# A change to a kernel

A Trainium2 kernel in Tile for eight cores. Each change is traced through the code before it is run; then its result is given, and at the end why.

## The inputs

From the reference program:

~~~python
kernel_name = 'mk_flamingo_gated_d1_seqx_r4_6cda47'
~~~

The reference program's inputs, by name, type and shape, before any split over the cores:

~~~text
x: bfloat16 [16, 256, 512]
ctx_2048: bfloat16 [16, 256, 512]
g_xattn: bfloat16 [1]
g_ffn: bfloat16 [1]
L0_xattn_time_decay: bfloat16 [512]
L0_xattn_time_first: bfloat16 [512]
L0_ffn_gate_w: bfloat16 [8, 512]
L0_ffn_wd: bfloat16 [8, 128, 512]
L0_ffn_bd: bfloat16 [8, 128]
L0_ffn_wu: bfloat16 [8, 512, 128]
L0_ffn_bu: bfloat16 [8, 512]
L0_ffn_ws_d: bfloat16 [128, 512]
L0_ffn_bs_d: bfloat16 [128]
L0_ffn_ws_u: bfloat16 [512, 128]
L0_ffn_bs_u: bfloat16 [512]
~~~

## The kernel

This version passes the check below.

~~~python
from contextlib import ExitStack
from concourse import mybir
from concourse.replica_groups import get_cc_xor_peer_info
BF = mybir.dt.bfloat16
F32 = mybir.dt.float32
ET = mybir.EngineType
ALU = mybir.AluOpType
ACT = mybir.ActivationFunctionType
AX = mybir.AxisListType
SHARD = ("core_a", "core_b", "hbm")
GROUPS = [list(range(8))]
LIFT = 30.0
def input_shard_spec():
    return {
        "x": (SHARD, None, None),
        "ctx_2048": (SHARD, None, None),
        "L0_ffn_wd": (SHARD, None, None),
        "L0_ffn_wu": (SHARD, None, None),
    }
def kernel(tc, ins, outs):
    nc = tc.nc
    V, S, P, T = nc.vector, nc.scalar, nc.gpsimd, nc.tensor
    out = outs[0]
    with (
        tc.sbuf_pool(name="const", bufs=1) as cp,
        tc.sbuf_pool(name="work", bufs=2) as wp,
        tc.psum_pool(name="ps", bufs=1) as pp,
    ):
        x_tok = cp.tile([128, 2, 2, 512], BF, name="x_tok")
        v_tok = cp.tile([128, 2, 2, 512], BF, name="v_tok")
        xr = ins["x"].rearrange("b (j p) c -> p b j c", p=128)
        vr = ins["ctx_2048"].rearrange("b (j p) c -> p b j c", p=128)
        sm = cp.tile([17, 128], BF, name="sm")
        gate8 = cp.tile([8, 512], BF, name="gate8")
        wd_n = cp.tile([128, 2, 512], BF, name="wd_n")
        wu_n = cp.tile([128, 2, 4, 128], BF, name="wu_n")
        brow = cp.tile([9, 512], BF, name="brow")
        gbc = cp.tile([128, 2], BF, name="gbc")
        r4 = lambda a: a.rearrange("(a p) -> a p", p=128)
        nc.sync.dma_start(out=x_tok[:, 0], in_=xr[:, 0])
        nc.scalar.dma_start(out=sm[0:4, :], in_=r4(ins["L0_xattn_time_first"]))
        nc.sync.dma_start(out=v_tok[:, 0], in_=vr[:, 0])
        nc.scalar.dma_start(out=sm[4:8, :], in_=r4(ins["L0_xattn_time_decay"]))
        nc.sync.dma_start(out=x_tok[:, 1], in_=xr[:, 1])
        nc.scalar.dma_start(out=gbc[:, 0:1], in_=ins["g_xattn"][:].partition_broadcast(128))
        nc.scalar.dma_start(out=gbc[:, 1:2], in_=ins["g_ffn"][:].partition_broadcast(128))
        nc.sync.dma_start(out=wd_n[:, 0], in_=ins["L0_ffn_wd"][0])
        nc.sync.dma_start(out=wu_n[:, 0], in_=ins["L0_ffn_wu"][0].rearrange("(a p) b -> p a b", p=128))
        nc.sync.dma_start(out=gate8[:], in_=ins["L0_ffn_gate_w"][:])
        nc.sync.dma_start(out=wd_n[:, 1], in_=ins["L0_ffn_ws_d"][:])
        nc.sync.dma_start(out=v_tok[:, 1], in_=vr[:, 1])
        nc.sync.dma_start(out=wu_n[:, 1], in_=ins["L0_ffn_ws_u"].rearrange("(a p) b -> p a b", p=128))
        nc.sync.dma_start(out=sm[8:16, :], in_=ins["L0_ffn_bd"][:])
        nc.sync.dma_start(out=sm[16:17, :], in_=r4(ins["L0_ffn_bs_d"]))
        nc.sync.dma_start(out=brow[0:8, :], in_=ins["L0_ffn_bu"][:])
        nc.sync.dma_start(out=brow[8:9, :], in_=ins["L0_ffn_bs_u"].rearrange("(a p) -> a p", a=1))
        epsc = cp.tile([128, 1], F32, name="epsc")
        identf = cp.tile([128, 128], F32, name="identf")
        identb = cp.tile([128, 128], BF, name="identb")
        onesb = cp.tile([128, 128], BF, name="onesb")
        onec = cp.tile([128, 1], F32, name="onec")
        tg = cp.tile([128, 2], F32, name="tg")
        c12 = cp.tile([128, 2, 4], F32, name="c12")
        wdec = cp.tile([128, 4], F32, name="wdec")
        st = cp.tile([128, 4, 6], F32, name="st")
        mv = cp.tile([128, 4, 2], F32, name="mv")
        rs1 = cp.tile([128, 4], F32, name="rs1")
        nm1 = cp.tile([128, 4], F32, name="nm1")
        o_t = cp.tile([128, 4, 512], BF, name="o_t")
        gath = cp.tile([128, 4, 8, 512], BF, name="gath")
        k_tok = cp.tile([128, 2, 2, 512], BF, name="k_tok")
        wsum = cp.tile([128, 2], F32, name="wsum")
        wjunk = cp.tile([128, 512], BF, name="wjunk")
        sjunk = cp.tile([128, 512], BF, name="sjunk")
        negm = cp.tile([128, 4], F32, name="negm")
        mhalf = cp.tile([128, 2], F32, name="mhalf")
        gT_b = cp.tile([128, 4, 8], BF, name="gT_b")
        wd_c = cp.tile([128, 2, 512], BF, name="wd_c")
        wmine = cp.tile([128, 2, 512], BF, name="wmine")
        wsh = cp.tile([128, 2, 512], BF, name="wsh")
        wall = cp.tile([128, 8, 1024], BF, name="wall")
        ngs = cp.tile([128, 8], F32, name="ngs")
        bdT = cp.tile([128, 9], F32, name="bdT")
        eu = cp.tile([128, 4], F32, name="eu")
        tgh = cp.tile([128, 1], F32, name="tgh")
        tt, qq = [], []
        for b in range(2):
            sh = dict(EE=([128, 2, 4, 256], BF), vT=([128, 4, 256], BF), EV=([128, 2, 4, 256], BF),
                      Aa=([128, 4, 257], F32), Bb=([128, 4, 257], F32), M=([128, 4], F32), b12=([128, 2, 4], F32))
            tt.append({n: cp.tile(shape, dt, name=n + str(b)) for n, (shape, dt) in sh.items()})
        for q in range(4):
            sh = dict(num=([128, 4, 128], F32), den=([128, 4, 128], F32), x1T=([128, 4, 128], F32),
                      x1b=([128, 4, 128], BF), x1l=([128, 4, 128], BF), hT=([128, 4, 128], BF), st2=([128, 6], F32),
                      mv2=([128, 2], F32), vv=([128, 1], F32), r2=([128, 1], F32), rbc=([128, 128], BF),
                      lg=([128, 8], F32), top=([128, 8], F32), dd=([128, 8], F32), mk=([128, 8], F32),
                      hs=([128, 1], F32), comb=([128, 9], BF), combT=([9, 128], BF))
            qq.append({n: cp.tile(shape, dt, name=n + "q" + str(q)) for n, (shape, dt) in sh.items()})
        def ln1_stats(b, j):
            V.bn_stats(st[:, 2 * b + j, :], x_tok[:, b, j, :])
        def ln1_aggr(b):
            sl = slice(2 * b, 2 * b + 2)
            for j in range(2):
                V.bn_aggr(mv[:, 2 * b + j, :], st[:, 2 * b + j, :])
            S.activation(rs1[:, sl], mv[:, sl, 1], ACT.Ln, bias=epsc[:])
            S.activation(rs1[:, sl], rs1[:, sl], ACT.Exp, scale=-0.5)
            P.tensor_scalar(negm[:, sl], mv[:, sl, 0], -1.0, 0.0, ALU.mult, ALU.add)
        def ln1_k(b, j):
            i = 2 * b + j
            if b == 0:
                V.tensor_scalar(k_tok[:, b, j, :], x_tok[:, b, j, :], mv[:, i, 0:1], rs1[:, i:i + 1],
                                ALU.subtract, ALU.mult)
            else:
                P.tensor_tensor(nm1[:, i:i + 1], negm[:, i:i + 1], rs1[:, i:i + 1], ALU.mult)
                P.tensor_scalar(k_tok[:, b, j, :], x_tok[:, b, j, :], rs1[:, i:i + 1], nm1[:, i:i + 1],
                                ALU.mult, ALU.add)
        def tr(src, b, h, name, tag="tr", bufs=3):
            ps = pp.tile([128, 2, 256], F32, name=name, tag=tag, bufs=bufs)
            for c2 in range(2):
                ct = 2 * h + c2
                for j in range(2):
                    T.matmul(ps[:, c2, j * 128:(j + 1) * 128], src[:, b, j, ct * 128:(ct + 1) * 128], identb[:],
                             start=True, stop=True)
            return ps
        def st_kt(b, h):
            tt[b]["kT", h] = tr(k_tok, b, h, "kT")
        def st_max(b, h):
            t, cs = tt[b], slice(2 * h, 2 * h + 2)
            V.tensor_reduce(t["M"][:, cs], t["kT", h][:], AX.X, ALU.max)
            V.tensor_tensor(t["b12"][:, :, cs], c12[:, :, cs],
                            t["M"][:, cs].unsqueeze(1).to_broadcast([128, 2, 2]), ALU.subtract)
        def st_exp(b, h, a, c2):
            t, ct = tt[b], 2 * h + c2
            S.activation(t["EE"][:, a, ct, :], t["kT", h][:, c2, :], ACT.Exp, bias=t["b12"][:, a, ct:ct + 1])
        def st_eu(b, ct):
            P.tensor_scalar(tt[b]["EE"][:, 1, ct, :], tt[b]["EE"][:, 0, ct, :], eu[:, ct:ct + 1], 0.0,
                            ALU.mult, ALU.add)
        def st_pv(b, h):
            tt[b]["pv", h] = tr(v_tok, b, h, "pv", "down", 2)
        def st_vT(b, h):
            S.activation(tt[b]["vT"][:, 2 * h:2 * h + 2, :], tt[b]["pv", h][:], ACT.Copy, scale=tg[:, 0:1])
        wb = lambda ct: wdec[:, ct:ct + 1].to_broadcast([128, 256])
        def js(q):
            return slice((q % 2) * 128, (q % 2) * 128 + 128)
        def scan(buf, src, q, cts):
            t, j = tt[q // 2], q % 2
            for ct in cts:
                init = 0.0 if j == 0 else t[buf][:, ct, 128:129]
                V.tensor_tensor_scan(t[buf][:, ct, 1 + 128 * j:129 + 128 * j],
                                     wdec[:, ct:ct + 1].to_broadcast([128, 128]), src[:, ct, js(q)], init,
                                     ALU.mult, ALU.add)
        def st_scanB(q, cts=range(4)):
            scan("Bb", tt[q // 2]["EE"][:, 0], q, cts)
        def st_denadd(q, h):
            t, cs = tt[q // 2], slice(2 * h, 2 * h + 2)
            if q % 2 == 0:
                P.tensor_copy(t["Bb"][:, cs, 0:1], t["EE"][:, 0, cs, 0:1])
            P.tensor_tensor(qq[q]["den"][:, cs], t["Bb"][:, cs, js(q)], t["EE"][:, 1, cs, js(q)], ALU.add)
        def st_EV(q, a, eng):
            t = tt[q // 2]
            eng.tensor_tensor(t["EV"][:, a, :, js(q)], t["EE"][:, a, :, js(q)], t["vT"][:, :, js(q)], ALU.mult)
        def st_scanA(q, cts=range(4)):
            scan("Aa", tt[q // 2]["EV"][:, 0], q, cts)
        def st_numadd(q, eng=P):
            t = tt[q // 2]
            if q % 2 == 0:
                P.tensor_copy(t["Aa"][:, :, 0:1], t["EV"][:, 0, :, 0:1])
            eng.tensor_tensor(qq[q]["num"][:], t["Aa"][:, :, js(q)], t["EV"][:, 1, :, js(q)], ALU.add)
        def st_den(q, split=False):
            dens = [qq[q]["den"][:, 2 * h:2 * h + 2] for h in range(2)] if split else [qq[q]["den"][:]]
            for den in dens:
                S.activation(den, den, ACT.Ln)
            for den in dens:
                S.activation(den, den, ACT.Exp, scale=-1.0)
        def st_px(q):
            ps = pp.tile([128, 4, 128], F32, name="px", tag="tr", bufs=3)
            for ct in range(4):
                T.matmul(ps[:, ct, :], x_tok[:, q // 2, q % 2, ct * 128:(ct + 1) * 128], identb[:],
                         start=True, stop=True)
            qq[q]["px"] = ps
        def st_y(q, eng=P):
            t = qq[q]
            eng.tensor_tensor(t["num"][:], t["num"][:], t["den"][:], ALU.mult)
        def st_x1(q):
            t = qq[q]
            V.tensor_tensor(t["x1T"][:], t["num"][:], t["px"][:], ALU.add)
        def st_x1b(q):
            P.tensor_copy(qq[q]["x1b"][:], qq[q]["x1T"][:])
        def st_x1l(q):
            P.tensor_tensor(qq[q]["x1l"][:], qq[q]["x1T"][:], qq[q]["x1b"][:], ALU.subtract)
        def st_wc(s):
            S.activation(wjunk[:], wd_n[:, s], ACT.Identity, scale=-1.0 / 512, accum_out=wsum[:, s:s + 1])
            P.tensor_scalar(wd_c[:, s], wd_n[:, s], 1.0, wsum[:, s:s + 1], ALU.mult, ALU.add)
        def st_wt(s):
            pw = pp.tile([128, 2, 512], BF, name="pw", tag="acc", bufs=2)
            for ct in range(4):
                T.transpose(pw[:, 1, ct * 128:(ct + 1) * 128], wu_n[:, s, ct], identb[:])
            for ct in range(4):
                T.transpose(pw[:, 0, ct * 128:(ct + 1) * 128], wd_c[:, s, ct * 128:(ct + 1) * 128], identb[:])
            return pw
        def st_gate1():
            ps_g = pp.tile([128, 4, 8], F32, name="ps_g", tag="small", bufs=1)
            for ct in range(4):
                T.matmul(ps_g[:, ct, :], gate8[:, ct * 128:(ct + 1) * 128], identb[:8, :8], start=True, stop=True)
            S.copy(gT_b[:], ps_g[:])
        def st_gate2():
            ps_m = pp.tile([128, 8], F32, name="ps_m", tag="small", bufs=1)
            for ct in range(4):
                T.matmul(ps_m[:], onesb[:], gT_b[:, ct, :], start=(ct == 0), stop=(ct == 3))
            S.activation(ngs[:], ps_m[:], ACT.Copy, scale=-1.0)
        def st_bdT():
            ps_b = pp.tile([128, 9], F32, name="ps_b", tag="small", bufs=1)
            T.matmul(ps_b[:], sm[:], identb[:17, 8:17], start=True, stop=True)
            S.copy(bdT[:], ps_b[:])
        def r_logits(q):
            t = qq[q]
            t["ps_t"] = pp.tile([128, 8], F32, name="ps_t", tag="small", bufs=1)
            for ct in range(4):
                T.matmul(t["ps_t"][:], t["x1b"][:, ct, :], gT_b[:, ct, :], start=(ct == 0), stop=False)
            for ct in range(4):
                T.matmul(t["ps_t"][:], t["x1l"][:, ct, :], gT_b[:, ct, :], start=False, stop=(ct == 3))
        def r_tok(q):
            t = qq[q]
            t["ps_x"] = pp.tile([128, 512], BF, name="ps_x", tag="tr", bufs=3)
            for ct in range(4):
                T.transpose(t["ps_x"][:, ct * 128:(ct + 1) * 128], t["x1b"][:, ct, :], identb[:])
        def r_bn(q):
            t = qq[q]
            V.bn_stats(t["st2"][:], t["ps_x"][:])
            V.bn_aggr(t["mv2"][:], t["st2"][:])
        def r_pow(q):
            t = qq[q]
            P.tensor_scalar(t["vv"][:], t["mv2"][:, 1:2], 1e-5, 1.0, ALU.add, ALU.mult)
            P.tensor_tensor(t["r2"][:], t["vv"][:], mhalf[:, 0:1], ALU.pow)
        def r_top(q, k):
            t = qq[q]
            if k == 0:
                V.scalar_tensor_tensor(t["lg"][:], ngs[:], t["mv2"][:, 0:1], t["ps_t"][:], ALU.mult, ALU.add)
            elif k == 1:
                V.max(t["top"][:], t["lg"][:])
            elif k == 2:
                V.tensor_scalar(t["hs"][:], t["top"][:, 0:1], t["top"][:, 1:2], -0.5, ALU.add, ALU.mult)
                V.tensor_scalar(t["mk"][:], t["lg"][:], t["top"][:, 1:2], tgh[:], ALU.is_ge, ALU.mult)
            else:
                V.tensor_scalar(t["dd"][:], t["lg"][:], t["hs"][:], None, ALU.add)
        def r_topall(q):
            for k in range(4):
                r_top(q, k)
        def r_rbc(q):
            t = qq[q]
            ps_r = pp.tile([128, 128], F32, name="ps_r", tag="tr", bufs=3)
            T.matmul(ps_r[:], t["r2"][:].to_broadcast([128, 128]), identf[:], start=True, stop=True)
            S.copy(t["rbc"][:], ps_r[:])
        def r_h(q):
            t = qq[q]
            V.tensor_tensor(t["hT"][:], t["x1b"][:], t["rbc"][:].unsqueeze(1).to_broadcast([128, 4, 128]), ALU.mult)
        def r_comb(q):
            t = qq[q]
            S.activation(t["dd"][:], t["dd"][:], ACT.Tanh, scale=t["r2"][:])
            V.scalar_tensor_tensor(t["comb"][:, 0:8], t["dd"][:], 1.0, t["mk"][:], ALU.add, ALU.mult)
        def r_combT(q):
            t = qq[q]
            ps_c = pp.tile([9, 128], F32, name="ps_c", tag="small", bufs=1)
            T.matmul(ps_c[:], t["comb"][:], identb[:], start=True, stop=True)
            S.copy(t["combT"][:], ps_c[:])
        def w_down(e, ct):
            t = wall[:, e, :] if e < 8 else wsh[:].rearrange("p a f -> p (a f)")
            return t[:, ct * 128:(ct + 1) * 128]
        def w_up(e):
            return wall[:, e, 512:1024] if e < 8 else wsh[:, 1, :]
        GRP = [[0, 1, 2, 3], [4, 5, 6], [7, 8]]
        def f_res(q):
            t = qq[q]
            t["acc"] = pp.tile([128, 512], F32, name="acc", tag="acc", bufs=2)
            for ct in range(4):
                T.matmul(t["acc"][:, ct * 128:(ct + 1) * 128], t["x1b"][:, ct, :], identb[:],
                         start=(ct == 0), stop=False, skip_group_check=True)
        def f_bias(q):
            t = qq[q]
            T.matmul(t["acc"][:], t["combT"][:], brow[:], start=False, stop=False, skip_group_check=True)
        def f_down(q, g):
            t, es = qq[q], GRP[g]
            pd = pp.tile([128, 4, 128], F32, name="pd", tag="down", bufs=2)
            for i, e in enumerate(es):
                for ct in range(4):
                    T.matmul(pd[:, i, :], w_down(e, ct), t["hT"][:, ct, :], start=(ct == 0), stop=(ct == 3))
            t["g", g] = wp.tile([128, 4, 128], BF, name="g", bufs=3)
            for i, e in enumerate(es):
                S.activation(t["g", g][:, i, :], pd[:, i, :], ACT.Gelu, bias=bdT[:, e:e + 1])
        def f_pc(q, g):
            t = qq[q]
            t["pc", g] = pp.tile([128, 4, 128], F32, name="pc", tag="tr", bufs=3)
            for i, e in enumerate(GRP[g]):
                T.matmul(t["pc", g][:, i, :], t["comb"][:, e:e + 1].to_broadcast([128, 128]), identb[:],
                         start=True, stop=True)
        def f_gw(q, g):
            t, n = qq[q], len(GRP[g])
            t["gw", g] = wp.tile([128, 4, 128], BF, name="gw", bufs=3)
            V.tensor_tensor(t["gw", g][:, :n], t["g", g][:, :n], t["pc", g][:, :n], ALU.mult)
        def f_up(q, g):
            t = qq[q]
            for i, e in enumerate(GRP[g]):
                T.matmul(t["acc"][:], t["gw", g][:, i, :], w_up(e), start=False,
                         stop=(e == 8), skip_group_check=True)
        def f_out(q):
            S.copy(o_t[:, q, :], qq[q]["acc"][:])
        def f_up_last(q, g):
            t = qq[q]
            for f in range(2):
                fs = slice(256 * f, 256 * f + 256)
                for i, e in enumerate(GRP[g]):
                    T.matmul(t["acc"][:, fs], t["gw", g][:, i, :], w_up(e)[:, fs], start=False,
                             stop=(e == 8), skip_group_check=True)
                if f == 0:
                    S.copy(o_t[:, q, fs], t["acc"][:, fs])
                else:
                    V.tensor_copy(o_t[:, q, fs], t["acc"][:, fs])
        outr = out.rearrange("(r b) (j p) c -> p b j r c", r=8, p=128)
        def gather(q, cc, f0=0, f1=512, si=None):
            ov = outr[:, q // 2, q % 2]
            sem = cc.sems[q if si is None else si]
            for arm in tc.SwitchCoreId([ET.Pool, ET.SP], n=128):
                rank = arm.logical % 8
                if rank != 0:
                    info = get_cc_xor_peer_info(arm.logical, rank)
                    cc.remote_dma(gath[:, q, rank, f0:f1], o_t[:, q, f0:f1], remote_sem=sem, pid=info.peer_pid,
                                  routing_id=info.peer_routing_id, dma_engine_mask=info.peer_dma_mask)
                else:
                    nc.sync.dma_start(out=ov[:, 0, f0:f1], in_=o_t[:, q, f0:f1])
                    cc.wait_entry_barrier(synchronizes=[gath[:, q, 1:8, f0:f1]])
                    tot = sum(bin(get_cc_xor_peer_info(arm.logical ^ r, r).peer_dma_mask).count("1")
                              for r in range(1, 8))
                    cc.wait_inc(sem, tot, acquire=[gath[:, q, 1:8, f0:f1]])
                    nc.sync.dma_start(out=ov[:, 1:8, f0:f1], in_=gath[:, q, 1:8, f0:f1])
        def warm(n):
            pwm = pp.tile([128, 512], F32, name="pwm", tag="down", bufs=2)
            for _ in range(n):
                T.matmul(pwm[:], onesb[:], wm_b[:], start=True, stop=True)
        wm_b = cp.tile([128, 512], BF, name="wm_b")
        with tc.manual_schedule(engines={ET.DVE, ET.Activation, ET.PE, ET.Pool}):
            S.preload_act_table_set("natural_log_exp_and_others")
            block = ExitStack()
            cw = block.enter_context(tc.collective(replica_groups=GROUPS, shared_outs=[wall[:]], sems=1))
            V.memset(epsc[:], 1e-5)
            P.memset(identf[:], 1.0)
            P.affine_select(out=identf[:], in_=identf[:], compare_op=ALU.is_equal, fill=0.0, base=0,
                            pattern=[[-1, 128]], channel_multiplier=1)
            V.memset(onesb[:], 1.0)
            V.memset(wm_b[:], 0.0)
            V.memset(onec[:], 1.0)
            V.memset(mhalf[:], -0.5)
            V.tensor_copy(identb[:], identf[:])
            ln1_stats(0, 0)
            ln1_stats(0, 1)
            ln1_aggr(0)
            ln1_stats(1, 0)
            ps_s = pp.tile([128, 8], F32, name="ps_s", tag="small", bufs=1)
            T.matmul(ps_s[:], sm[0:8, :], identb[:8, :8], start=True, stop=True)
            ln1_k(0, 0)
            V.tensor_scalar(c12[:, 0, :], ps_s[:, 0:4], 70.0, 0.0, ALU.min, ALU.max)
            ln1_k(0, 1)
            V.tensor_scalar(c12[:, 0, :], c12[:, 0, :], -1.0, LIFT, ALU.mult, ALU.add)
            V.tensor_scalar(eu[:], ps_s[:, 0:4], 70.0, None, ALU.min)
            V.tensor_tensor(c12[:, 1, :], eu[:], c12[:, 0, :], ALU.add)
            P.tensor_scalar(tg[:], gbc[:], 20.0, 1.0, ALU.min, ALU.mult)
            st_wc(0)
            S.activation(wdec[:], ps_s[:, 4:8], ACT.Exp)
            S.activation(wdec[:], wdec[:], ACT.Exp, scale=-1.0)
            S.activation(tg[:], tg[:], ACT.Exp, scale=2.0)
            S.activation(tg[:], tg[:], ACT.Ln, bias=onec[:])
            S.activation(tg[:], tg[:], ACT.Exp, scale=-1.0)
            P.tensor_scalar(tg[:], tg[:], -2.0, 1.0, ALU.mult, ALU.add)
            P.tensor_scalar(tgh[:], tg[:, 1:2], 0.5, 0.0, ALU.mult, ALU.add)
            st_kt(0, 0)
            st_kt(0, 1)
            st_pv(0, 0)
            st_pv(0, 1)
            st_max(0, 0)
            st_max(0, 1)
            ln1_stats(1, 1)
            for h in range(2):
                for c2 in range(2):
                    st_exp(0, h, 0, c2)
            ln1_aggr(1)
            for h in range(2):
                for c2 in range(2):
                    st_exp(0, h, 1, c2)
            st_vT(0, 0)
            st_vT(0, 1)
            ln1_k(1, 0)
            ln1_k(1, 1)
            pw0 = st_wt(0)
            S.copy(wmine[:], pw0[:])
            inc = cw.remote_dma_broadcast_einops(
                wall[:], wmine[:].rearrange("p a f -> p (a f)"), remote_sem=cw.sems[0], repeat="R p f -> S p R f")
            cw.wait_inc(cw.sems[0], inc, acquire=[wall[:]])
            block.close()
            st_scanB(0)
            st_scanB(1, [0, 1])
            st_EV(0, 0, V)
            st_EV(0, 1, V)
            st_scanA(0)
            st_denadd(0, 0)
            st_denadd(0, 1)
            st_den(0)
            st_kt(1, 0)
            st_kt(1, 1)
            st_max(1, 0)
            st_max(1, 1)
            st_numadd(0)
            st_y(0)
            st_scanB(1, [2, 3])
            st_denadd(1, 0)
            st_denadd(1, 1)
            st_gate1()
            st_px(0)
            for h in range(2):
                for c2 in range(2):
                    st_exp(1, h, 0, c2)
            st_gate2()
            st_wc(1)
            for h in range(2):
                for c2 in range(2):
                    st_exp(1, h, 1, c2)
            st_scanB(2)
            st_x1(0)
            st_x1b(0)
            st_scanB(3)
            st_den(1)
            st_pv(1, 0)
            st_pv(1, 1)
            pw1 = st_wt(1)
            r_tok(0)
            for q in (2, 3):
                st_denadd(q, 0)
                st_denadd(q, 1)
            st_den(2)
            r_bn(0)
            r_pow(0)
            st_EV(1, 0, V)
            st_EV(1, 1, V)
            st_scanA(1)
            st_x1l(0)
            st_vT(1, 0)
            st_vT(1, 1)
            st_den(3, True)
            r_rbc(0)
            S.preload_act_table_set("gelu_and_others")
            r_h(0)
            f_res(0)
            st_bdT()
            warm(4)
            st_px(1)
            st_numadd(1, V)
            f_down(0, 0)
            r_logits(0)
            r_topall(0)
            for t in qq:
                P.tensor_copy(t["comb"][:, 8:9], tg[:, 1:2])
            st_y(1, V)
            st_EV(2, 1, P)
            cc = block.enter_context(tc.collective(replica_groups=GROUPS, shared_outs=[gath[:]], sems=5))
            r_comb(0)
            st_x1(1)
            st_x1b(1)
            st_x1l(1)
            def ffn(q):
                nxt = q < 3
                f_down(q, 1)
                f_pc(q, 0)
                if nxt and q:
                    r_tok(q + 1)
                if q == 0:
                    S.copy(wsh[:], pw1[:])
                f_gw(q, 0)
                r_combT(q)
                f_down(q, 2)
                f_pc(q, 1)
                if q == 0:
                    r_tok(q + 1)
                if nxt:
                    r_bn(q + 1)
                    r_pow(q + 1)
                    r_logits(q + 1)
                if q < 2:
                    st_EV(q + 2, 0, V)
                f_gw(q, 1)
                f_up(q, 0)
                f_bias(q)
                if nxt:
                    r_rbc(q + 1)
                    r_topall(q + 1)
                if q < 2:
                    st_scanA(q + 2, [0, 1])
                if nxt:
                    r_h(q + 1)
                if q < 2:
                    st_scanA(q + 2, [2, 3])
                    st_px(q + 2)
                f_pc(q, 2)
                f_up(q, 1)
                f_gw(q, 2)
                if nxt:
                    f_res(q + 1)
                    f_down(q + 1, 0)
                    r_comb(q + 1)
                    if q < 2:
                        st_numadd(q + 2)
                        st_y(q + 2)
                        st_x1(q + 2)
                        st_x1b(q + 2)
                        st_x1l(q + 2)
                    if q == 0:
                        st_EV(3, 1, P)
                    f_up(q, 2)
                    f_out(q)
                    if q > 0:
                        gather(q - 1, cc)
                else:
                    gather(q - 1, cc)
                    f_up_last(q, 2)
            for q in range(4):
                ffn(q)
            gather(3, cc, 0, 256, 3)
            gather(3, cc, 256, 512, 4)
            block.close()
~~~

## The check

Each version is built for the chip and then run in the instruction-level simulator with its race detector on. The run must end, and the outputs must be finite and agree with the reference within bounds. A version can fail by a data race, a semaphore race, a deadlock, NaN or inf, wrong values, a read of memory that it has not written, or a refusal by the build. The simulator fills memory that was never written with NaN and refuses most reads of bytes that still belong to an earlier tile. Tile gives a tile its slot at its first write; tiles of one tag take their slots in the order in which the code first writes them, while other ready work may be reordered; a deadlock over slots is found when the kernel is built.

## Change 1, to the kernel above

~~~diff
--- before.py
+++ after.py
@@ -83,6 +83,8 @@
         bdT = cp.tile([128, 9], F32, name="bdT")
         eu = cp.tile([128, 4], F32, name="eu")
         tgh = cp.tile([128, 1], F32, name="tgh")
+        sgn = cp.tile([128, 1], F32, name="sgn")
+        lnt = cp.tile([128, 1], F32, name="lnt")
         tt, qq = [], []
         for b in range(2):
             sh = dict(EE=([128, 2, 4, 256], BF), vT=([128, 4, 256], BF), EV=([128, 2, 4, 256], BF),
@@ -137,7 +139,7 @@
         def st_pv(b, h):
             tt[b]["pv", h] = tr(v_tok, b, h, "pv", "down", 2)
         def st_vT(b, h):
-            S.activation(tt[b]["vT"][:, 2 * h:2 * h + 2, :], tt[b]["pv", h][:], ACT.Copy, scale=tg[:, 0:1])
+            S.activation(tt[b]["vT"][:, 2 * h:2 * h + 2, :], tt[b]["pv", h][:], ACT.Copy, scale=sgn[:])
         wb = lambda ct: wdec[:, ct:ct + 1].to_broadcast([128, 256])
         def js(q):
             return slice((q % 2) * 128, (q % 2) * 128 + 128)
@@ -170,7 +172,7 @@
             for den in dens:
                 S.activation(den, den, ACT.Ln)
             for den in dens:
-                S.activation(den, den, ACT.Exp, scale=-1.0)
+                S.activation(den, den, ACT.Exp, scale=-1.0, bias=lnt[:])
         def st_px(q):
             ps = pp.tile([128, 4, 128], F32, name="px", tag="tr", bufs=3)
             for ct in range(4):
@@ -253,9 +255,11 @@
         def r_h(q):
             t = qq[q]
             V.tensor_tensor(t["hT"][:], t["x1b"][:], t["rbc"][:].unsqueeze(1).to_broadcast([128, 4, 128]), ALU.mult)
+        def r_tanh(q):
+            t = qq[q]
+            S.activation(t["dd"][:], t["dd"][:], ACT.Tanh, scale=t["r2"][:])
         def r_comb(q):
             t = qq[q]
-            S.activation(t["dd"][:], t["dd"][:], ACT.Tanh, scale=t["r2"][:])
             V.scalar_tensor_tensor(t["comb"][:, 0:8], t["dd"][:], 1.0, t["mk"][:], ALU.add, ALU.mult)
         def r_combT(q):
             t = qq[q]
@@ -370,6 +374,10 @@
             S.activation(tg[:], tg[:], ACT.Exp, scale=-1.0)
             P.tensor_scalar(tg[:], tg[:], -2.0, 1.0, ALU.mult, ALU.add)
             P.tensor_scalar(tgh[:], tg[:, 1:2], 0.5, 0.0, ALU.mult, ALU.add)
+            P.tensor_tensor(lnt[:], tg[:, 0:1], tg[:, 0:1], ALU.mult)
+            P.tensor_scalar(lnt[:], lnt[:], 1e-35, 1.0, ALU.max, ALU.mult)
+            P.tensor_scalar(sgn[:], tg[:, 0:1], 0.0, 2.0, ALU.is_ge, ALU.mult)
+            P.tensor_scalar(sgn[:], sgn[:], -1.0, 1.0, ALU.add, ALU.mult)
             st_kt(0, 0)
             st_kt(0, 1)
             st_pv(0, 0)
@@ -381,6 +389,8 @@
                 for c2 in range(2):
                     st_exp(0, h, 0, c2)
             ln1_aggr(1)
+            S.activation(lnt[:], lnt[:], ACT.Ln)
+            P.tensor_scalar(lnt[:], lnt[:], 0.5, 0.0, ALU.mult, ALU.add)
             for h in range(2):
                 for c2 in range(2):
                     st_exp(0, h, 1, c2)
@@ -390,46 +400,48 @@
             ln1_k(1, 1)
             pw0 = st_wt(0)
             S.copy(wmine[:], pw0[:])
+            st_scanB(0)
+            st_scanB(1)
+            st_denadd(0, 0)
+            st_denadd(0, 1)
+            st_den(0)
             inc = cw.remote_dma_broadcast_einops(
                 wall[:], wmine[:].rearrange("p a f -> p (a f)"), remote_sem=cw.sems[0], repeat="R p f -> S p R f")
             cw.wait_inc(cw.sems[0], inc, acquire=[wall[:]])
             block.close()
-            st_scanB(0)
-            st_scanB(1, [0, 1])
             st_EV(0, 0, V)
             st_EV(0, 1, V)
             st_scanA(0)
-            st_denadd(0, 0)
-            st_denadd(0, 1)
-            st_den(0)
+            st_denadd(1, 0)
+            st_denadd(1, 1)
             st_kt(1, 0)
             st_kt(1, 1)
             st_max(1, 0)
             st_max(1, 1)
-            st_numadd(0)
-            st_y(0)
-            st_scanB(1, [2, 3])
-            st_denadd(1, 0)
-            st_denadd(1, 1)
+            st_numadd(0, V)
+            st_y(0, V)
             st_gate1()
             st_px(0)
             for h in range(2):
                 for c2 in range(2):
                     st_exp(1, h, 0, c2)
             st_gate2()
+            st_bdT()
             st_wc(1)
+            st_x1(0)
+            st_x1b(0)
+            st_den(1)
             for h in range(2):
                 for c2 in range(2):
                     st_exp(1, h, 1, c2)
             st_scanB(2)
-            st_x1(0)
-            st_x1b(0)
             st_scanB(3)
-            st_den(1)
             st_pv(1, 0)
             st_pv(1, 1)
+            st_vT(1, 0)
+            st_vT(1, 1)
+            r_tok(0)
             pw1 = st_wt(1)
-            r_tok(0)
             for q in (2, 3):
                 st_denadd(q, 0)
                 st_denadd(q, 1)
@@ -440,15 +452,12 @@
             st_EV(1, 1, V)
             st_scanA(1)
             st_x1l(0)
-            st_vT(1, 0)
-            st_vT(1, 1)
+            warm(4)
+            r_rbc(0)
             st_den(3, True)
-            r_rbc(0)
             S.preload_act_table_set("gelu_and_others")
             r_h(0)
             f_res(0)
-            st_bdT()
-            warm(4)
             st_px(1)
             st_numadd(1, V)
             f_down(0, 0)
@@ -457,8 +466,8 @@
             for t in qq:
                 P.tensor_copy(t["comb"][:, 8:9], tg[:, 1:2])
             st_y(1, V)
-            st_EV(2, 1, P)
             cc = block.enter_context(tc.collective(replica_groups=GROUPS, shared_outs=[gath[:]], sems=5))
+            r_tanh(0)
             r_comb(0)
             st_x1(1)
             st_x1b(1)
@@ -481,18 +490,21 @@
                     r_bn(q + 1)
                     r_pow(q + 1)
                     r_logits(q + 1)
-                if q < 2:
-                    st_EV(q + 2, 0, V)
+                if q == 0:
+                    st_EV(2, 1, P)
+                    st_EV(2, 0, V)
                 f_gw(q, 1)
                 f_up(q, 0)
                 f_bias(q)
                 if nxt:
                     r_rbc(q + 1)
                     r_topall(q + 1)
+                    r_tanh(q + 1)
                 if q < 2:
                     st_scanA(q + 2, [0, 1])
                 if nxt:
                     r_h(q + 1)
+                    r_comb(q + 1)
                 if q < 2:
                     st_scanA(q + 2, [2, 3])
                     st_px(q + 2)
@@ -502,15 +514,15 @@
                 if nxt:
                     f_res(q + 1)
                     f_down(q + 1, 0)
-                    r_comb(q + 1)
                     if q < 2:
-                        st_numadd(q + 2)
-                        st_y(q + 2)
+                        st_numadd(q + 2, V)
+                        st_y(q + 2, V)
                         st_x1(q + 2)
                         st_x1b(q + 2)
                         st_x1l(q + 2)
                     if q == 0:
                         st_EV(3, 1, P)
+                        st_EV(3, 0, V)
                     f_up(q, 2)
                     f_out(q)
                     if q > 0:
~~~

### Trace

1. The diff, hunk by hunk.
 - Two new [128, 1] F32 tiles in pool `const`: `sgn` and `lnt`.
 - `st_vT`: the scale operand changes from `tg[:, 0:1]` to `sgn[:]`.
 - `st_den`: the Exp gains `bias=lnt[:]`.
 - `r_comb` is split into `r_tanh` (Activation, on `dd`) and `r_comb` (DVE).
 - Four Pool instructions build `lnt` and `sgn`; later an Ln and a Pool halving finish `lnt`.
 - `st_scanB(0)`, all of `st_scanB(1)`, `st_denadd(0, *)` and `st_den(0)` move ahead of the weight broadcast.
 - `st_denadd(1, *)` moves earlier; `st_numadd(0)` and `st_y(0)` move to DVE; `st_bdT`, `st_x1(0)`, `st_x1b(0)` and `st_den(1)` move earlier (tag `small`, tag `tr`).
 - `st_vT(1, *)` and `r_tok(0)` go before `st_wt(1)`; `warm(4)` and `r_rbc(0)` go before `st_den(3)` (tags `down`, `tr`, `acc`).
 - `st_EV(2, 1, P)` moves into `ffn(0)`, and `st_EV(3, 0, V)` moves from `ffn(1)` to the end of `ffn(0)`.
 - `r_tanh(q + 1)` and `r_comb(q + 1)` move ahead of `f_down(q + 1, 0)`; `st_numadd(q + 2)` and `st_y(q + 2)` move to DVE.

2. The arithmetic of the gate. Before, vT = tg·v and y = num/den. Now `lnt` = 0.5·ln(max(tg², 1e-35)) = ln|tg|, and the Exp gives exp(-ln den + ln|tg|) = |tg|/den. `sgn` is (tg ≥ 0)·2 − 1, so ±1, and vT = ±v. The product is again tg·num/den. With tg = 0, the floor gives |tg| about 3e-18 and ln about −80.6, halved to −40.3; no infinity arises. ±v is exact in bf16, so rounding does not grow. The Trainium skill's ScalarE page states func(scale·in + bias), which fits the new bias: it is added after the multiplication by −1.

3. Who writes `lnt` and `sgn` before use? `P.tensor_tensor(lnt...)` and `P.tensor_scalar(sgn...)` follow the last write of `tg`. `S.activation(lnt[:], lnt[:], ACT.Ln)` and the Pool multiply by 0.5 stand after `ln1_aggr(1)`. The first reader of `sgn` is `st_vT(0, 0)`, after it; the first reader of the finished `lnt` is `st_den(0)`, after it. All these are traced tile accesses, so Pool to Activation to Pool to Activation carries semaphores. `tg[:, 1:2]` is left intact for `tgh` and `comb`. All operands are [128, 1] F32 in SBUF; Pool touches no PSUM here. Is `is_ge` or `max` on Pool a legality risk? Both are elementwise operations of the same two-operation form in which Pool already runs `min` and `add`; the Trainium skill does not list per-operation limits for Pool, so a small residue remains.

4. The moved scans. `scanB(0)` writes Bb columns 1..128 with initial 0.0; `scanB(1)` reads column 128 and writes 129..256. `denadd(0)` copies EE column 0 into Bb column 0 and reads 0..127. `denadd(1)` reads 128..255, all written by the now complete `scanB(1)`. EE(0) for both a values is produced by `st_exp(0, ...)` earlier. No column is read unwritten.

5. Does the broadcast still have its ordering? `S.copy(wmine[:], pw0[:])` precedes it; the inserted DVE, Pool and Activation work touches Bb, EE, den and `lnt` only, not `wmine` or `wall`. `inc`, `wait_inc` and `block.close()` are in the same order. If Pool holds the wait, `denadd(0)` is now ahead of it and needs nothing from a peer. No semaphore count changes.

6. The stretch up to `ffn`, by engine, with manual order.
 DVE: scanB(0), scanB(1), EV(0,0), EV(0,1), scanA(0), max(1,*), numadd(0), y(0), x1(0), scanB(2), scanB(3), r_bn(0), EV(1,*), scanA(1), r_h(0).
 Pool, up to x1l(0): denadd(0), the weight broadcast, denadd(1), the Aa column 0 copy, wd_c(1), x1b(0), denadd(2), denadd(3), r_pow(0), x1l(0).
 Activation: den(0), gT_b copy, exp(1,h,0), ngs, bdT, wc(1), den(1), exp(1,h,1), vT(1,*), den(2), rbc(0) copy, den(3).
 PE: kt(1,*), gate1, px(0), gate2, bdT, pv(1,*), r_tok(0), wt(1), warm, r_rbc(0), f_res(0), px(1), f_down(0,0).
 Cross edges: numadd(0) waits on Pool's Aa copy, which waits on EV(0,0), earlier on DVE. den(1) waits on denadd(1), which needs scanB(0), scanB(1) and exp(0) and stands behind the broadcast on Pool. r_tok(0) waits on x1b(0), which waits on x1(0), which waits on y(0) and px(0). The rbc(0) copy waits on r_pow(0), which waits on r_bn(0), which waits on r_tok(0). None points back.

7. PSUM slots there. Tag `small`, one slot: ps_s, ps_g, ps_m, ps_b, ps_t. Each is emptied by Activation (`gT_b`, `ngs`, `bdT`) in that same order, before anything that needs the next one. Tag `tr`, three slots: kT00 and kT01 take two, kT10 the third, kT11 and px0 those that exp(0) frees. ps_x0 reads x1b(0), which waits on x1(0), the last reader of px0, so px0's slot is free by then. ps_r0 reads r2 from r_pow(0), which waits on r_bn(0), the last reader of ps_x0, and px1 can take ps_r0's slot after the rbc(0) copy, which needs nothing from px1. Tag `down`: pv10 and pv11 are emptied by vT(1,*), now before r_tok(0) in program order; `pwm` takes the first and pd(0,0) the second. Tag `acc`: pw0, pw1, acc0, unchanged.

8. Could `r_tok(0)` before `st_wt(1)` close a loop? `wd_c(1)` on Pool precedes x1b(0) and needs only `wsum` from Activation's wc(1). wc(1) is behind `bdT`, which PE issues before r_tok(0). The chain runs one way.

9. `ffn(0)`. PE: f_down(0,1), pc00, combT(0), f_down(0,2), pc01, r_tok(1), r_logits(1), f_up(0,0), f_bias, r_rbc(1), px(2), pc02, f_up(0,1), f_res(1), f_down(1,0), f_up(0,2). Activation: combT copy, gelus, rbc(1) copy, tanh(1), then gelus of f_down(1,0). Tanh(1) waits on `dd` from r_topall(1), which follows gw(0,1) on DVE; gw(0,1) needs pc01 and g(0,1), both issued earlier. r_comb(1) on DVE waits on tanh(1), which does not need f_down(1,0). So the new position is acyclic.
 `tr` slots: ps_r1 can take pc00's after gw(0,0), px2 takes ps_x1's after r_bn(1), and pc02 one that gw(0,1) or the rbc(1) copy frees. In `ffn(1)`: pc10 can take the other slot that gw(0,1) or the rbc(1) copy freed, and ps_x2 that of pc02 after gw(0,2); ps_x2 reads x1b(2), which waits on x1(2). x1(2) waits on numadd(2), which waits on Pool's Aa copy; Pool holds only r_pow(1) and EV(2,1) ahead of it.

10. Names written before reading. EV(2,0) and EV(2,1) are both before scanA(2) and numadd(2) in `ffn(0)`. EV(3,0) and EV(3,1) are at the end of `ffn(0)`, before scanA(3) and numadd(3) in `ffn(1)`; vT(1,*) is long done. The two a halves are disjoint, so Pool and DVE do not collide. `if q == 0` drops EV at q = 1, correctly replaced by the line at the end of `ffn(0)`. The middle trip q = 2 runs r_tanh(3) and r_comb(3); q = 3 runs neither, and `comb(3)` is complete. Pool's new place for EV(2,1) delays no gather, since the first one is in `ffn(1)`.

11. Does the earlier r_comb(q + 1) overwrite something still read? `comb` is per q, so pc(q, 2) reads another tile; column 8 was written earlier. `mk` and `dd` are written by r_topall(q + 1), before it. Moves to DVE keep one PSUM tensor input at most: numadd and y use SBUF only, and x1 has only `px`.

12. Activation tables: the Ln and Exp uses, including the new Ln, stand before the gelu preload, and r_tanh stands after it, as Tanh did before. Nothing found fails. The riskiest new access is r_comb(1) waiting on tanh(1) ahead of scanA(2) and gw(0,2); it closes with `r_topall(q + 1)` followed by `r_tanh(q + 1)` before `f_down(q + 1, 0)`. The residue is Pool's `is_ge`. The forecast is a pass.

Verdict before the run: it passes the check (chance of passing: 88 in 100).

### Result

The version passed the check.

## Why change 1 passed

A near version deadlocked:

~~~text
concourse.bass_interp.DeadlockException: Deadlock detected!
Tile pwm_472 (needed by I-473, InstMatmult from kernel.py::341) is waiting for a slot of tag 'down' of pool 'ps' (bufs=2); all of that tag's slots are held by pv_429, pv_434.
If the tiles on a line above must be live at the same time, raise bufs= for their tag or give some of them another tag.
Core 0, ins I-474, InstMatmult from kernel.py::341 deadlocked waiting for instruction I-473, InstMatmult from kernel.py::341 to start in instruction I-474
Core 0, ins I-475, InstMatmult from kernel.py::341 deadlocked waiting for instruction I-474, InstMatmult from kernel.py::341 to start in instruction I-475
[cut]
~~~

From that version to this one:

~~~diff
--- before.py
+++ after.py
@@ -439,4 +439,6 @@
             st_pv(1, 0)
             st_pv(1, 1)
+            st_vT(1, 0)
+            st_vT(1, 1)
             r_tok(0)
             pw1 = st_wt(1)
@@ -454,5 +456,4 @@
             r_rbc(0)
             st_den(3, True)
-            st_vT(1, 0)
             S.preload_act_table_set("gelu_and_others")
             r_h(0)
@@ -468,5 +469,4 @@
             cc = block.enter_context(tc.collective(replica_groups=GROUPS, shared_outs=[gath[:]], sems=5))
             r_tanh(0)
-            st_vT(1, 1)
             r_comb(0)
             st_x1(1)
~~~

The place most easily broken is tag `down` (`bufs=2`) around the moved `warm(4)`. `st_pv(1, 0)` and `st_pv(1, 1)` fill both slots, and each is freed only when the matching `st_vT` has read it. Change 1 puts `warm(4)` ahead of `r_rbc(0)` on the tensor engine, so `pwm` needs a slot before that matmul can issue. `st_vT(1, 0)` and `st_vT(1, 1)` now stand right after the `pv` pair, ahead of `r_tok(0)`. On Activation they precede the `S.copy(t["rbc"][:], ps_r[:])` of `r_rbc(0)`, so they wait on nothing behind `warm(4)`.

In the near version `st_vT(1, 0)` stood after `r_rbc(0)` and `st_den(3, True)`. `pwm` waits for it, it waits behind the `rbc` copy, and that copy waits for a matmul queued behind `pwm`. The message names `pwm_472` waiting and `pv_429, pv_434` holding both slots. The loop through `rbc` follows from the printed order; the message does not spell it out.

`st_vT(1, 1)` stood after `r_tanh(0)`. Whether that place alone would also deadlock is not shown: nothing reads `pwm`, so its slot can come free for `f_down(0, 0)` once its matmuls are done (not run). The kernel before change 1 was safe because both `st_vT` calls preceded `r_rbc(0)` and `warm(4)` followed it. The rule comes from the message and the check's text.

On a chip. No chip run of this version is shown, and a pass in the simulator leaves that open.

The trace in hindsight. The forecast was right. Step 7 decided it, with "emptied by vT(1,*), now before r_tok(0)", together with step 6's Activation order; neither draws the loop that another order would make.

Step 7 is false in "Each is emptied by Activation": DVE also reads `ps_s` (`c12`, `eu`), and `ps_t` is read by `V.scalar_tensor_tensor`. Step 12 is false in "ahead of scanA(2)": `st_scanA(q + 2, [0, 1])` precedes `r_comb(q + 1)`, and only `[2, 3]` follows it. Step 4 is false in "all written by the now complete scanB(1)": column 128 is written by `st_scanB(0)`, and `st_scanB(1)` writes 129..256; it is still written before it is read. Step 5's "only" leaves out `wdec`, which the moved scans read. Step 9's Activation list is wrong at its head: the gelus of `f_down(0, 1)` and `S.copy(wsh[:], pw1[:])` come before the `combT` copy.

Step 5's "If Pool holds the wait" was a guess: by default `wait_inc` holds no engine. Step 3's doubt over `is_ge` on Pool is settled for the build and simulator only.

To carry over. When an instruction that takes a slot of a full PSUM tag is moved earlier on the tensor engine in a manual order, check that for at least one of the tiles holding that tag's slots each reader sits, on its own engine, ahead of anything waiting for a matmul behind the moved one.
